# A change to a kernel

A Trainium2 kernel in raw Bass. Each change is traced through the code before it is run; then its result is given, and at the end why.

## The kernel

This version passes the check below.

~~~python
from contextlib import ExitStack
import numpy as np
import concourse.bass as bass
from concourse import mybir
P = 128
OWN = P - 1
D = 256
H = 4
C = D // H
KD = D // P
BATCH = 31
ROWS = 32
VALS = D + H
BIG = float(2.0 ** 100)
LEAKY = 0.2
NORM_EPS = 1e-12
LN_EPS = 1e-5
SUM_EPS = 1e-16
F32 = mybir.dt.float32
BF16 = mybir.dt.bfloat16
I32 = mybir.dt.int32
ALU = mybir.AluOpType
ACT = mybir.ActivationFunctionType
class Shapes:
    def __init__(self, nodes, edges, attrs):
        self.nodes, self.edges, self.attrs = nodes, edges, attrs
        self.tiles = -(-edges // OWN)
        self.blocks = -(-nodes // P)
        self.rows = self.blocks * P
        self.cols = self.tiles * OWN + 1
        self.ka = -(-attrs // 32) * 16
        self.front, self.behind = self.rows - 2, self.rows - 1
        assert nodes <= self.rows - 2
class Lane:
    def __init__(self, sem):
        self.sem, self.count, self.program, self.seen = sem, 0, [], {}
    def _add(self, build, after, sem, step):
        waits = []
        for mark in after:
            if mark is not None and self.seen.get(id(mark[0]), 0) < mark[1]:
                self.seen[id(mark[0])] = mark[1]
                waits.append(mark)
        self.program.append((waits, build, sem, step))
    def do(self, build, after=()):
        self._add(build, after, self.sem, 1)
        self.count += 1
        return self.sem, self.count
    def dma(self, build, slot, after=()):
        self._add(build, after, slot.sem, 16)
        slot.count += 16
        return slot.sem, slot.count
    def hold(self, after):
        self._add(None, after, None, 0)
    def play(self, eng):
        for waits, build, sem, step in self.program:
            for s, value in waits:
                eng.wait_ge(s, value)
            if build is not None:
                build(eng).then_inc(sem, step)
class Slot:
    def __init__(self, sem):
        self.sem, self.count = sem, 0
class Phase:
    def __init__(self, nc, name):
        self.nc, self.name, self.stack = nc, name, ExitStack()
    def __enter__(self):
        self.stack.__enter__()
        self.pe, self.dve, self.act, self.pool, self.sp = (
            Lane(self.sem(n)) for n in ("pe", "dve", "act", "pool", "sp"))
        return self
    def sb(self, name, shape, dtype=F32):
        return self.stack.enter_context(self.nc.sbuf_tensor(f"{self.name}_{name}", shape, dtype))
    def psum(self, name):
        return self.stack.enter_context(self.nc.psum_tensor(f"{self.name}_{name}", [P, 512], F32))
    def sem(self, name):
        return self.stack.enter_context(self.nc.semaphore(f"{self.name}_{name}_done"))
    def slots(self, name, n):
        return [Slot(self.sem(f"{name}{i}")) for i in range(n)]
    def __exit__(self, kind, *rest):
        if kind is None:
            with self.nc.Block() as block:
                for start, lane in ((block.tensor, self.pe), (block.vector, self.dve), (block.scalar, self.act),
                                    (block.gpsimd, self.pool), (block.sync, self.sp)):
                    start(lane.play)
        return self.stack.__exit__(kind, *rest)
def rows_of(table, index):
    return dict(in_=table, in_offset=bass.IndirectOffsetOnAxis(ap=index, axis=0))
def constants(nc, keep, t, s):
    k = {}
    def sb(name, shape, dtype=F32):
        k[name] = keep.enter_context(nc.sbuf_tensor(name, shape, dtype))
        return k[name]
    ident = sb("ident", [P, P])
    slot_of = sb("slot_of", [P, P])
    upto = sb("upto", [P, P])
    run_end = sb("run_end", [P, s.tiles])
    src = sb("src_sb", [P, s.tiles], I32)
    dst = sb("dst_sb", [P, s.tiles], I32)
    weight = sb("weight_sb", [P, s.tiles])
    last_row = sb("last_row", [P, s.blocks], I32)
    has_edge = sb("has_edge", [P, s.blocks])
    groups = -(-s.tiles // P)
    with Phase(nc, "setup") as ph:
        pe, dve, pool, sp = ph.pe, ph.dve, ph.pool, ph.sp
        load = ph.slots("load", 5)
        got_src = sp.dma(lambda e: e.dma_start(src[:], t["src_cols"]), load[0])
        got_dst = sp.dma(lambda e: e.dma_start(dst[:], t["dst_cols"]), load[0])
        got_w = sp.dma(lambda e: e.dma_start(weight[:], t["weight_cols"]), load[0])
        z = pool.do(lambda e: e.memset(ident[:], 0.0))
        m_id = pool.do(lambda e: e.affine_select(
            out=ident[:], in_=ident[:], compare_op=ALU.not_equal, fill=1.0, base=0,
            pattern=[[-1, P]], channel_multiplier=1), [z])
        iota = ph.sb("iota", [P, P])
        m_io = pool.do(lambda e: e.iota(iota[:], pattern=[[1, P]], base=0, channel_multiplier=0,
                                        allow_small_or_imprecise_dtypes=True))
        a = pool.do(lambda e: e.iota(slot_of[:], pattern=[[1, P]], base=0, channel_multiplier=0,
                                     allow_small_or_imprecise_dtypes=True))
        a = pool.do(lambda e: e.memset(slot_of[:, 0:1], float(P - 1)), [a])
        b = pool.do(lambda e: e.memset(upto[:], 1.0))
        b = pool.do(lambda e: e.affine_select(
            out=upto[:], in_=upto[:], compare_op=ALU.is_ge, fill=0.0, base=0,
            pattern=[[1, P]], channel_multiplier=-1), [b])
        b = pool.do(lambda e: e.memset(upto[:, 0:1], 1.0), [b])
        d_int = [ph.sb(f"d_int{i}", [P, P], I32) for i in range(2)]
        d_f = [ph.sb(f"d_f{i}", [P, P]) for i in range(2)]
        same = [ph.sb(f"same{i}", [P, P]) for i in range(2)]
        ends = [ph.sb(f"ends{i}", [P, P]) for i in range(2)]
        turned = ph.psum("turned")
        zero = [dve.do(lambda e, x=x: e.memset(x[:], 0.0)) for x in same + ends]
        same_m = zero[:2]
        copied = [None, None]
        pe_read = [zero[2], zero[3]]
        for g in range(groups):
            n, u = min(P, s.tiles - g * P), g % 2
            m = sp.dma(lambda e, g=g, n=n, u=u: e.dma_start(d_int[u][0:n, :], t["dst_rows"][g * P:g * P + n, :]),
                       load[1 + u], [copied[u]])
            m = copied[u] = dve.do(lambda e, n=n, u=u: e.tensor_copy(d_f[u][0:n, :], d_int[u][0:n, :]), [m, same_m[u]])
            m = same_m[u] = dve.do(lambda e, n=n, u=u: e.tensor_tensor(
                same[u][0:n, 0:P - 1], d_f[u][0:n, 1:P], d_f[u][0:n, 0:P - 1], ALU.is_equal), [m, same_m[u]])
            m = dve.do(lambda e, n=n, u=u: e.tensor_tensor_scan(
                ends[u][0:n, ::-1], same[u][0:n, ::-1], iota[0:n, ::-1], 0.0, ALU.mult, ALU.max),
                [m, m_io, pe_read[u]])
            m = pe_read[u] = pe.do(lambda e, n=n, u=u: e.transpose(
                turned[:, u * P:u * P + n], ends[u][0:n, :], ident[0:n, 0:n]), [m, m_id])
            dve.do(lambda e, g=g, n=n, u=u: e.tensor_copy(
                run_end[:, g * P:g * P + n], turned[:, u * P:u * P + n]), [m])
            pe_read[u] = (dve.sem, dve.count)
        sp.hold([got_src, got_dst, got_w])
    return k
def single_rows(nc, keep, t, s):
    batches = -(-s.tiles // BATCH)
    singles = keep.enter_context(nc.sbuf_tensor("singles", [1, batches, H * ROWS + 1], F32))
    with Phase(nc, "single") as ph:
        dve, sp = ph.dve, ph.sp
        ends = ph.sb("ends", [1, 2, s.tiles], I32)
        endf = ph.sb("endf", [1, 2, s.tiles])
        pen = ph.sb("pen", [1, s.tiles])
        load = ph.slots("load", 1)[0]
        sp.dma(lambda e: e.dma_start(ends[:, 0, :], t["dst_cols"][0:1, :]), load)
        m = sp.dma(lambda e: e.dma_start(ends[:, 1, :], t["dst_cols"][P - 1:P, :]), load)
        z = dve.do(lambda e: e.memset(singles[:], -BIG))
        m = dve.do(lambda e: e.tensor_copy(endf[:], ends[:]), [m])
        m = dve.do(lambda e: e.tensor_tensor(pen[:], endf[:, 0, :], endf[:, 1, :], ALU.not_equal), [m])
        m = dve.do(lambda e: e.tensor_scalar(pen[:], pen[:], -BIG, None, ALU.mult), [m])
        for j in range(batches):
            n = min(BATCH, s.tiles - j * BATCH)
            for h in range(H):
                dve.do(lambda e, j=j, n=n, h=h: e.tensor_copy(
                    singles[:, j, ROWS * h + 1:ROWS * h + 1 + n], pen[:, j * BATCH:j * BATCH + n]), [m, z])
    return singles
class RunSums:
    GROUP = 4
    def __init__(self, ph, k, s, width, table):
        self.ph, self.k, self.s, self.width, self.table = ph, k, s, width, table
        self.mask = ph.sb("run_mask", [P, 3, P])
        self.vals = ph.sb("vals", [P, 3, width])
        self.out = [ph.psum("sum0"), ph.psum("sum1")]
        self.rows = ph.sb("sum_rows", [P, 2, self.GROUP, width])
        self.stores = ph.slots("store", 2)
        self.product, self.evac, self.stored = {}, {}, {}
        self.view = table.rearrange("(t p) c -> p t c", p=P)
    def make_mask(self, i):
        k, u = self.k, i % 3
        return self.ph.dve.do(lambda e: e.scalar_tensor_tensor(
            self.mask[:, u, :], k["slot_of"][:], k["run_end"][:, i:i + 1], k["upto"][:], ALU.is_le, ALU.mult),
            [self.product.get(i - 3)])
    def carry(self, i, after, scale=None):
        act, dve, v = self.ph.act, self.ph.dve, self.vals
        w, u = self.width, i % 3
        if i == 0:
            return dve.do(lambda e: e.memset(v[0:1, u, :], 0.0), after)
        prev = self.out[(i - 1) % 2]
        if scale is None:
            return act.do(lambda e: e.activation(v[0:1, u, :], prev[0:1, 0:w], ACT.Copy),
                          after + [self.product[i - 1]])
        m = dve.do(lambda e: e.tensor_tensor(
            v[0:1, u, 0:D].rearrange("p (h c) -> p h c", h=H), prev[0:1, 0:D].rearrange("p (h c) -> p h c", h=H),
            scale.unsqueeze(2).to_broadcast([1, H, C]), ALU.mult), after + [self.product[i - 1]])
        return dve.do(lambda e: e.tensor_tensor(v[0:1, u, D:w], prev[0:1, D:w], scale, ALU.mult), [m])
    def sum(self, i, after):
        ph, w, u, grp = self.ph, self.width, i % 3, self.GROUP
        out = self.out[i % 2]
        self.product[i] = ph.pe.do(lambda e: e.matmul(
            out[:, 0:w], self.mask[:, u, :], self.vals[:, u, :], start=True, stop=True),
            after + [self.evac.get(i - 2)])
        g, q = i // grp, i % grp
        self.evac[i] = ph.act.do(lambda e: e.activation(
            self.rows[:, g % 2, q, :], out[:, 0:w], ACT.Copy), [self.product[i], self.stored.get(g - 2)])
        if q == grp - 1 or i == self.s.tiles - 1:
            self.stored[g] = ph.sp.dma(lambda e: e.dma_start(
                self.view[:, g * grp:g * grp + q + 1, :], self.rows[:, g % 2, 0:q + 1, :]),
                self.stores[g % 2], [self.evac[i]])
    def finish(self):
        self.ph.sp.hold([(x.sem, x.count) for x in self.stores])
def edge_pass_weighted(nc, k, t, s, table):
    with Phase(nc, "e0") as ph:
        pe, dve, act, pool, sp = ph.pe, ph.dve, ph.act, ph.pool, ph.sp
        NX = 6
        x = ph.sb("x", [P, NX, D])
        got = ph.slots("x", NX)
        sums = RunSums(ph, k, s, D, table)
        ident = k["ident"]
        load = ph.slots("load", 1)[0]
        num = ph.sb("num", [P, s.tiles], I32)
        part = ph.sb("part", [P, s.tiles], I32)
        hi = ph.sb("hi", [P, s.tiles])
        lo = ph.sb("lo", [P, s.tiles])
        iota = ph.sb("iota", [P, P], BF16)
        one_hi = ph.sb("one_hi", [P, 2, s.blocks], BF16)
        one_lo = ph.sb("one_lo", [P, 2, P], BF16)
        count = ph.psum("count")
        m = sp.dma(lambda e: e.dma_start(num[:], t["dst_next_cols"]), load)
        m1 = dve.do(lambda e: e.tensor_scalar(part[:], num[:], P.bit_length() - 1, None, ALU.arith_shift_right), [m])
        m_hi = dve.do(lambda e: e.tensor_copy(hi[:], part[:]), [m1])
        m2 = dve.do(lambda e: e.tensor_scalar(part[:], num[:], P - 1, None, ALU.bitwise_and), [m_hi])
        m_lo = dve.do(lambda e: e.tensor_copy(lo[:], part[:]), [m2])
        m_io = pool.do(lambda e: e.iota(iota[:], pattern=[[1, P]], base=0, channel_multiplier=0,
                                        allow_small_or_imprecise_dtypes=True))
        counted = {}
        weighted, carried = {}, {}
        mask = {}
        for i in range(s.tiles + 2):
            if i < s.tiles:
                u = i % NX
                m_x = pool.dma(lambda e, i=i, u=u: e.indirect_dma_start(
                    out=x[:, u, :], out_offset=None, **rows_of(t["x_rows"], k["src_sb"][:, i:i + 1])),
                    got[u], [weighted.get(i - NX)])
                mask[i] = sums.make_mask(i)
                m = dve.do(lambda e, i=i: e.tensor_scalar(one_lo[:, i % 2, :], iota[:], lo[:, i:i + 1], None, ALU.is_equal),
                           [m_lo, m_io, counted.get(i - 2)])
                m = dve.do(lambda e, i=i: e.tensor_scalar(one_hi[:, i % 2, :], iota[:, 0:s.blocks], hi[:, i:i + 1], None,
                                                          ALU.is_equal), [m_hi, counted.get(i - 2)])
                counted[i] = pe.do(lambda e, i=i: e.matmul(
                    count[0:s.blocks, 0:P], one_hi[:, i % 2, :], one_lo[:, i % 2, :],
                    start=(i == 0), stop=(i == s.tiles - 1)), [m])
                weighted[i] = act.do(lambda e, i=i, u=u: e.activation(
                    sums.vals[:, i % 3, :], x[:, u, :], ACT.Copy, scale=k["weight_sb"][:, i:i + 1]),
                    [m_x, sums.product.get(i - 3)])
                c = sums.carry(i, [weighted[i]])
                sums.sum(i, [mask[i], c])
        sums.finish()
        B = s.blocks
        cnt = ph.sb("cnt", [B, P])
        run = ph.sb("run", [B, P])
        before = ph.sb("before", [B, B])
        has = ph.sb("has", [B, P])
        base = ph.sb("base", [B, 1])
        small = ph.psum("small")
        m_b = pool.do(lambda e: e.memset(before[:], 1.0))
        m_b = pool.do(lambda e: e.affine_select(
            out=before[:], in_=before[:], compare_op=ALU.is_ge, fill=0.0, base=-1,
            pattern=[[1, B]], channel_multiplier=-1), [m_b])
        m = dve.do(lambda e: e.tensor_copy(cnt[:], count[0:B, 0:P]), [counted[s.tiles - 1]])
        m_has = dve.do(lambda e: e.tensor_scalar(has[:], cnt[:], 0.0, None, ALU.is_gt), [m])
        m = dve.do(lambda e: e.tensor_tensor_scan(run[:], cnt[:], cnt[:], 0.0, ALU.add, ALU.bypass), [m])
        m2 = pe.do(lambda e: e.matmul(small[0:B, 0:1], before[:], run[:, P - 1:P], start=True, stop=True), [m, m_b])
        m2 = dve.do(lambda e: e.tensor_copy(base[:], small[0:B, 0:1]), [m2])
        m = dve.do(lambda e: e.tensor_scalar(run[:], run[:], base[:, 0:1], -1.0, ALU.add, ALU.add), [m, m2])
        m = dve.do(lambda e: e.tensor_scalar(run[:], run[:], 0.0, None, ALU.max), [m])
        m = pe.do(lambda e: e.transpose(small[:, 128:128 + B], run[:], ident[0:B, 0:B]), [m, m2])
        m_has = pe.do(lambda e: e.transpose(small[:, 256:256 + B], has[:], ident[0:B, 0:B]), [m_has])
        dve.do(lambda e: e.tensor_copy(k["last_row"][:], small[:, 128:128 + B]), [m_has])
        dve.do(lambda e: e.tensor_copy(k["has_edge"][:], small[:, 256:256 + B]), [m_has])
def edge_pass_attention(nc, name, k, t, s, w_edge, kv_rows, q_rows, singles, table):
    CH = 8
    STEPS = 14
    LAG = BATCH + STEPS
    NV, NKV, NQ, NE = LAG + 4, 6, 6, 3
    ident = k["ident"]
    batches = -(-s.tiles // BATCH)
    T = s.tiles
    with Phase(nc, name) as ph:
        pe, dve, act, pool, sp = ph.pe, ph.dve, ph.act, ph.pool, ph.sp
        sums = RunSums(ph, k, s, VALS, table)
        we = ph.sb("we", [s.ka, 2, D])
        ea = ph.sb("ea", [s.ka, NE, 2, CH * OWN + 1])
        kv = ph.sb("kv", [P, NKV, 2, D])
        q = ph.sb("q", [P, NQ, D])
        kj = ph.sb("kj", [P, 2, D])
        vj = ph.sb("vj", [P, NV, D])
        logit = ph.sb("logit", [P, 2, H, ROWS])
        ex = ph.sb("ex", [P, 2, H, ROWS])
        pe_e = [ph.psum("e0"), ph.psum("e1")]
        flat, back, small = ph.psum("flat"), ph.psum("back"), ph.psum("small")
        d_int = ph.sb("d_int", [P, 2, P], I32)
        d_f = ph.sb("d_f", [P, P])
        pen = ph.sb("pen", [P, 2, P + 1])
        lr = ph.sb("lr", [P, 2, P])
        fw = ph.sb("fw", [P, P])
        mx = ph.sb("mx", [P, P])
        ends = ph.sb("ends", [P, 2])
        RW = H * ROWS
        row_f = ph.sb("row_f", [1, RW + 2])
        row_b = ph.sb("row_b", [1, RW + 2])
        out_f = ph.sb("out_f", [1, RW + 2])
        out_b = ph.sb("out_b", [1, RW + 2])
        old = ph.sb("old", [1, H])
        scale = ph.sb("scale", [1, 2, H])
        got_kv, got_q, got_ea, got_d = (ph.slots(n, c) for n, c in (("kv", NKV), ("q", NQ), ("ea", NE), ("d", 2)))
        w_slot = ph.slots("w", 1)[0]
        got_w = sp.dma(lambda e: e.dma_start(we[:], w_edge), w_slot)
        z0 = dve.do(lambda e: e.memset(logit[:], 0.0))
        z1 = dve.do(lambda e: e.memset(pen[:], 0.0))
        z2 = dve.do(lambda e: e.memset(row_f[:], -BIG))
        z3 = dve.do(lambda e: e.memset(out_f[:], -BIG))
        z4 = dve.do(lambda e: e.memset(out_b[:], -BIG))
        z5 = dve.do(lambda e: e.memset(old[:], -BIG))
        ea_mark, ea_read, e_done = {}, {}, {}
        kj_read, v_written, v_read, dots = {}, {}, {}, {}
        turned, ex_ready, scaled = {}, {}, {}
        st = {}
        pen_read, lr_read, ex_read = {}, {}, {}
        def load_attrs(c):
            n = min(CH, T - c * CH) * OWN + 1
            ea_mark[c] = sp.dma(lambda e: e.dma_start(
                ea[:, c % NE, :, 0:n], t["attr_cols"][:, :, c * CH * OWN:c * CH * OWN + n]),
                got_ea[c % NE], [ea_read.get(c - NE)])
        def gather(i):
            u, w = i % NKV, i % NQ
            st["kv", i] = pool.dma(lambda e: e.indirect_dma_start(
                out=kv[:, u, :, :].rearrange("p a d -> p (a d)"), out_offset=None,
                **rows_of(kv_rows, k["src_sb"][:, i:i + 1])), got_kv[u], [v_written.get(i - NKV), kj_read.get(i - NKV)])
            st["q", i] = pool.dma(lambda e: e.indirect_dma_start(
                out=q[:, w, :], out_offset=None, **rows_of(q_rows, k["dst_sb"][:, i:i + 1])),
                got_q[w], [dots.get(i - NQ)])
        def logits(i):
            c, off = i // CH, (i % CH) * OWN
            for a in range(2):
                m = pe.do(lambda e, a=a: e.matmul(
                    pe_e[i % 2][:, 0:D], ea[:, c % NE, a, off:off + P], we[:, a, :], start=(a == 0), stop=(a == 1)),
                    [ea_mark[c], got_w, v_written.get(i - 2), kj_read.get(i - 2)])
            ea_read[c] = m
            j, r = i // BATCH, i % BATCH + 1
            mk = kj_read[i] = dve.do(lambda e: e.tensor_tensor(
                kj[:, i % 2, :], kv[:, i % NKV, 0, :], pe_e[i % 2][:, 0:D], ALU.add), [st["kv", i], m, dots.get(i - 2)])
            v_written[i] = dve.do(lambda e: e.tensor_tensor(
                vj[:, i % NV, :], kv[:, i % NKV, 1, :], pe_e[i % 2][:, 0:D], ALU.add), [v_read.get(i - NV)])
            for h in range(H):
                hs = slice(h * C, h * C + C)
                m = dve.do(lambda e, h=h, hs=hs: e.tensor_tensor_reduce(
                    kj[:, i % 2, hs], kj[:, i % 2, hs], q[:, i % NQ, hs], 1.0, 0.0, ALU.mult, ALU.add,
                    logit[:, j % 2, h, r:r + 1]), [mk, st["q", i], z0, turned.get(j - 2)])
            dots[i] = m
        def penalties(j):
            n = min(BATCH, T - j * BATCH)
            for h in range(H):
                m = sp.dma(lambda e, h=h: e.dma_start(
                    d_int[ROWS * h + 1:ROWS * h + 1 + n, j % 2, :], t["dst_rows"][j * BATCH:j * BATCH + n, :]),
                    got_d[j % 2], [st.get(("d", j - 2)), st["dz"]])
            m = st["d", j] = dve.do(lambda e: e.tensor_copy(d_f[:], d_int[:, j % 2, :]), [m, st.get(("ne", j - 1))])
            m = st["ne", j] = dve.do(lambda e: e.tensor_tensor(
                pen[:, j % 2, 1:P], d_f[:, 1:P], d_f[:, 0:P - 1], ALU.not_equal), [m, z1, pen_read.get(j - 2)])
            st["pen", j] = dve.do(lambda e: e.tensor_scalar(
                pen[:, j % 2, 1:P], pen[:, j % 2, 1:P], -BIG, None, ALU.mult), [m])
        st["dz"] = dve.do(lambda e: e.memset(d_int[:], 0))
        def forward(out, data, j, initial, after):
            return dve.do(lambda e: e.tensor_tensor_scan(
                out[:], pen[:, j % 2, 0:P], data, initial, ALU.add, ALU.max), after)
        def backward(out, data, j, initial, after):
            return dve.do(lambda e: e.tensor_tensor_scan(
                out[:, ::-1], pen[:, j % 2, 1:P + 1][:, ::-1], data[:, ::-1], initial, ALU.add, ALU.max), after)
        def setup_step(j, step):
            n = min(BATCH, T - j * BATCH)
            last = j * BATCH + n - 1
            lrj = lr[:, j % 2, :]
            if step == 0:
                m = turned[j] = pe.do(lambda e: e.transpose(
                    flat[:, 0:P], logit[:, j % 2, :, :].rearrange("p h r -> p (h r)"), ident[:]),
                    [dots[last], st.get("lr")])
                st["lr"] = act.do(lambda e: e.activation(
                    lrj, flat[:, 0:P], ACT.Copy, scale=1.0 / float(np.sqrt(C))), [m, lr_read.get(j - 2)])
            elif step == 1:
                m = forward(fw, lrj, j, -BIG, [st["lr"], st["pen", j], st.get("mx")])
                st["mx0"] = backward(mx, fw[:], j, -BIG, [m, st.get("exd"), st.get("edge_rows")])
            elif step == 2:
                m = pe.do(lambda e: e.transpose(small[0:1, 0:RW], mx[:, P - 1:P], ident[:]), [st["mx0"], st.get("small")])
                st["firsts"] = pe.do(lambda e: e.transpose(small[0:1, RW:2 * RW], mx[:, 0:1], ident[:]), [m])
            elif step == 3:
                both = []
                z = [z2, dve.do(lambda e: e.memset(row_b[:], -BIG), [st.get("outs")])]
                for row, at in ((row_f, 0), (row_b, RW)):
                    both.append(dve.do(lambda e, row=row, at=at: e.tensor_copy(
                        row[:, 1:1 + RW].rearrange("p (h r) -> p h r", h=H)[:, :, 1:1 + n],
                        small[0:1, at:at + RW].rearrange("p (h r) -> p h r", h=H)[:, :, 1:1 + n]),
                        [st["firsts"], st.get("outs"), st.get("old"), *z]))
                both.append(dve.do(lambda e: e.tensor_tensor_scan(
                    out_f[:, 1:1 + RW], singles[:, j, 0:RW], row_f[:, 1:1 + RW], -BIG, ALU.add, ALU.max),
                    [*both, z3, st.get("across")]))
                st["outs"] = dve.do(lambda e: e.tensor_tensor_scan(
                    out_b[:, 1:2 + RW][:, ::-1], singles[:, j, :][:, ::-1], row_b[:, 1:2 + RW][:, ::-1], -BIG,
                    ALU.add, ALU.max), [*both, z4])
                st["fs"] = both[-1]
            elif step == 4:
                m = pe.do(lambda e: e.transpose(back[:, P:P + 1], out_f[0:1, 0:RW], ident[0:1, 0:1]),
                          [st["outs"], st["fs"], st.get("ends"), st.get("exc")])
                st["across"] = pe.do(lambda e: e.transpose(back[:, P + 1:P + 2], out_b[0:1, 2:2 + RW], ident[0:1, 0:1]), [m])
            elif step == 5:
                st["ends"] = dve.do(lambda e: e.tensor_copy(ends[:], back[:, P:P + 2]), [st["across"], st.get("mx")])
                m = forward(fw, lrj, j, ends[:, 0:1], [st["ends"], st["mx0"]])
                st["mx"] = pen_read[j] = backward(mx, fw[:], j, ends[:, 1:2], [m, st["firsts"]])
            elif step == 6:
                m = st["exd"] = lr_read[j] = dve.do(
                    lambda e: e.tensor_tensor(lrj, lrj, mx[:], ALU.subtract), [st["mx"]])
                lr_read[j] = st["exp"] = act.do(lambda e: e.activation(lrj, lrj, ACT.Exp), [m])
                m = pe.do(lambda e: e.transpose(small[0:1, 0:RW], mx[:, 0:1], ident[:]), [st["mx"], *[st["outs"]]])
                st["edge_rows"] = pe.do(lambda e: e.transpose(small[0:1, RW:2 * RW], mx[:, P - 1:P], ident[:]), [m])
            elif step == 7:
                m = pe.do(lambda e: e.transpose(back[:, 0:P], lrj, ident[:]), [st["exp"], st.get("exc"), st["ends"]])
                lr_read[j] = m
                st["exc"] = ex_ready[j] = act.do(lambda e: e.activation(
                    ex[:, j % 2, :, :].rearrange("p h r -> p (h r)"), back[:, 0:P], ACT.Copy), [m, ex_read.get(j - 2)])
                first = small[0:1, 0:RW].rearrange("p (h r) -> p h r", h=H)[:, :, 1]
                final = small[0:1, RW:2 * RW].rearrange("p (h r) -> p h r", h=H)[:, :, n]
                m = dve.do(lambda e: e.tensor_tensor(scale[:, j % 2, :], old[:], first, ALU.subtract),
                           [st["edge_rows"], z5, scaled.get(j - 2), st.get("old")])
                st["scale", j] = act.do(lambda e: e.activation(scale[:, j % 2, :], scale[:, j % 2, :], ACT.Exp), [m])
                m = dve.do(lambda e: e.tensor_copy(old[:], final), [m])
                st["small"] = st["old"] = dve.do(lambda e: e.tensor_copy(
                    row_f[:, 1:1 + RW].rearrange("p (h r) -> p h r", h=H)[:, :, 0], final), [m, st["fs"]])
        def weigh_and_sum(i):
            j, r, u = i // BATCH, i % BATCH + 1, i % 3
            ww = ex[:, j % 2, :, r]
            m_mask = sums.make_mask(i)
            m_v = v_read[i] = dve.do(lambda e: e.tensor_tensor(
                sums.vals[:, u, 0:D].rearrange("p (h c) -> p h c", h=H),
                vj[:, i % NV, :].rearrange("p (h c) -> p h c", h=H),
                ww.unsqueeze(2).to_broadcast([P, H, C]), ALU.mult),
                [ex_ready[j], v_written[i], sums.product.get(i - 3)])
            m_w = act.do(lambda e: e.activation(sums.vals[:, u, D:VALS], ww, ACT.Copy), [sums.product.get(i - 3), ex_ready[j]])
            ex_read[j] = m_w
            if r == 1 and i > 0:
                m_c = scaled[j] = sums.carry(i, [m_v, m_w, st["scale", j]], scale=scale[:, j % 2, :])
            else:
                m_c = sums.carry(i, [m_v, m_w])
            ex_read[j] = m_c if r == 1 else m_w
            sums.sum(i, [m_mask, m_v, m_w, m_c])
        for c in range(NE - 1):
            load_attrs(c)
        todo, begin = {}, 0
        for j in range(batches):
            begin = max(min(T, (j + 1) * BATCH), begin + 8)
            for step in range(8):
                todo.setdefault(begin + step, []).append((j, step))
        AHEAD = 4
        for i in range(AHEAD):
            gather(i)
        for i in range(T + LAG):
            if i < T:
                if i % CH == 0 and i // CH + NE - 1 < -(-T // CH):
                    load_attrs(i // CH + NE - 1)
                if i % BATCH == 0:
                    penalties(i // BATCH)
                if i + AHEAD < T:
                    gather(i + AHEAD)
                logits(i)
            for j, step in todo.get(i, ()):
                setup_step(j, step)
            if 0 <= i - LAG < T:
                weigh_and_sum(i - LAG)
        sums.finish()
class NodeTools:
    def __init__(self, ph, k):
        self.ph, self.k = ph, k
        self.stats = ph.sb("stats", [P, 2, 6])
        self.mv = ph.sb("mv", [P, 2, 2])
        self.rs = ph.sb("rs", [P, 2])
        self.eps = ph.sb("eps", [P, 1])
        self.eps_ok = ph.dve.do(lambda e: e.memset(self.eps[:], LN_EPS))
        self.read = {}
    def layernorm(self, b, out, x, after):
        dve, act, u = self.ph.dve, self.ph.act, b % 2
        m = dve.do(lambda e: e.bn_stats(self.stats[:, u, :], x), [*after, self.read.get(b - 2)])
        m1 = dve.do(lambda e: e.bn_aggr(self.mv[:, u, :], self.stats[:, u, :]), [m])
        m = act.do(lambda e: e.activation(self.rs[:, u:u + 1], self.mv[:, u, 1:2], ACT.Sqrt, bias=self.eps[:, 0:1]),
                   [m1, self.eps_ok])
        m = dve.do(lambda e: e.reciprocal(self.rs[:, u:u + 1], self.rs[:, u:u + 1]), [m])
        self.read[b] = dve.do(lambda e: e.tensor_scalar(
            out, x, self.mv[:, u, 0:1], self.rs[:, u:u + 1], ALU.subtract, ALU.mult), [m, m1])
        return self.read[b]
class Turn:
    def __init__(self, ph, k, name):
        self.ph, self.k = ph, k
        self.psum = ph.psum(f"{name}_turn")
        self.cols = ph.sb(f"{name}_cols", [P, 2, KD, P])
        self.copied, self.used = {}, {}
    def __call__(self, b, x, after):
        ph, u = self.ph, b % 2
        for a in range(KD):
            m = ph.pe.do(lambda e, a=a: e.transpose(
                self.psum[:, a * P:(a + 1) * P], x[:, a * P:(a + 1) * P], self.k["ident"][:]),
                [*after, self.copied.get(b - 1)])
        self.copied[b] = ph.act.do(lambda e: e.activation(
            self.cols[:, u, :, :].rearrange("p a n -> p (a n)"), self.psum[:, 0:KD * P], ACT.Copy),
            [m, self.used.get(b - 2)])
        return self.copied[b]
class Project:
    def __init__(self, ph, k, s, t, conv, turn, tables):
        self.ph, self.turn, self.tables = ph, turn, tables
        self.w = ph.sb("w_proj", [P, KD, 4 * D])
        self.bias = ph.sb("b_proj", [P, 4 * D])
        self.psum = [ph.psum("proj0"), ph.psum("proj1")]
        self.rows = ph.sb("proj_rows", [P, 2, 4 * D])
        self.stores = ph.slots("proj", 2)
        load = ph.slots("proj_w", 1)[0]
        ph.sp.dma(lambda e: e.dma_start(self.w[:], t[f"w_proj{conv}"]), load)
        self.got = ph.sp.dma(lambda e: e.dma_start(self.bias[:], t[f"b_proj{conv}"].to_broadcast([P, 4 * D])), load)
        self.added, self.stored = {}, {}
    def __call__(self, b, cols_ready):
        ph, u = self.ph, b % 2
        kv, qs = self.tables
        for half in range(2):
            cs = slice(half * 2 * D, (half + 1) * 2 * D)
            for a in range(KD):
                m = ph.pe.do(lambda e, a=a, cs=cs, half=half: e.matmul(
                    self.psum[half][:, 0:2 * D], self.turn.cols[:, u, a, :], self.w[:, a, cs],
                    start=(a == 0), stop=(a == KD - 1)), [cols_ready, self.got, self.added.get((b - 1, half))])
            self.turn.used[b] = m
            self.added[b, half] = ph.dve.do(lambda e, cs=cs, half=half: e.tensor_tensor(
                self.rows[:, u, cs], self.psum[half][:, 0:2 * D], self.bias[:, cs], ALU.add),
                [m, self.stored.get(b - 2)])
        r = slice(b * P, (b + 1) * P)
        ph.sp.dma(lambda e: e.dma_start(kv[r, :], self.rows[:, u, 0:2 * D]), self.stores[u], [self.added[b, 0]])
        ph.sp.dma(lambda e: e.dma_start(qs[0][r, :], self.rows[:, u, 2 * D:3 * D]), self.stores[u], [self.added[b, 1]])
        self.stored[b] = ph.sp.dma(lambda e: e.dma_start(qs[1][r, :], self.rows[:, u, 3 * D:4 * D]), self.stores[u])
    def finish(self):
        self.ph.sp.hold([(x.sem, x.count) for x in self.stores])
def gather_sums(ph, k, s, width, table, n=3):
    buf = ph.sb("agg", [P, n, width])
    slots = ph.slots("agg", n)
    marks, read = {}, {}
    def fetch(b):
        if b < s.blocks:
            marks[b] = ph.pool.dma(lambda e: e.indirect_dma_start(
                out=buf[:, b % n, :], out_offset=None, **rows_of(table, k["last_row"][:, b:b + 1])),
                slots[b % n], [read.get(b - n)])
    return buf, marks, read, fetch
def node_pass_resnorm(nc, k, t, s, sums_table, x1_table, tables):
    with Phase(nc, "n0") as ph:
        pe, dve, act, sp = ph.pe, ph.dve, ph.act, ph.sp
        tools = NodeTools(ph, k)
        agg, agg_got, agg_read, fetch = gather_sums(ph, k, s, D, sums_table)
        w12 = ph.sb("w12", [P, 2, KD, D])
        bias = ph.sb("bias", [P, 2, D])
        NX = 4
        x = ph.sb("x", [P, NX, D])
        xt = ph.sb("xt", [P, NX, KD, P])
        y = ph.sb("y", [P, 2, D])
        nb = ph.sb("nb", [P, 2, D])
        o = ph.sb("o", [P, 2, D])
        o2 = ph.sb("o2", [P, 2, D])
        x1 = ph.sb("x1", [P, 3, D])
        ss = ph.sb("ss", [P, 2])
        lin = [ph.psum("lin0"), ph.psum("lin1")]
        turn_y, turn_x = Turn(ph, k, "y"), Turn(ph, k, "x")
        project = Project(ph, k, s, t, 1, turn_x, tables)
        load_w = ph.slots("w", 1)[0]
        sp.dma(lambda e: e.dma_start(w12[:, 0, :, :], t["w1"]), load_w)
        sp.dma(lambda e: e.dma_start(w12[:, 1, :, :], t["w2"]), load_w)
        sp.dma(lambda e: e.dma_start(bias[:, 0, :], t["b1"].to_broadcast([P, D])), load_w)
        m_w = sp.dma(lambda e: e.dma_start(bias[:, 1, :], t["b2"].to_broadcast([P, D])), load_w)
        m_bias = dve.do(lambda e: e.tensor_tensor(bias[:, 0, :], bias[:, 0, :], bias[:, 1, :], ALU.add), [m_w])
        got_x, stores = ph.slots("x", NX), ph.slots("x1", 3)
        x_mark, x_read, lin_read, lin_done, x1_done, x1_stored, o_read = {}, {}, {}, {}, {}, {}, {}
        def load(b):
            if b < s.blocks:
                u = b % NX
                sp.dma(lambda e: e.dma_start(x[:, u, :], t["x_rows"][b * P:(b + 1) * P, :]), got_x[u],
                       [x_read.get(b - NX), lin_done.get(b - NX)])
                x_mark[b] = sp.dma(lambda e: e.dma_start(xt[:, u, :, :], t["x_cols"][:, :, b * P:(b + 1) * P]), got_x[u])
                fetch(b)
        def first(b):
            u, v = b % 2, b % 3
            m = dve.do(lambda e: e.tensor_scalar(nb[:, u, :], agg[:, v, :], k["has_edge"][:, b:b + 1], None, ALU.mult),
                       [agg_got[b]])
            agg_read[b] = m
            m1 = dve.do(lambda e: e.tensor_tensor(y[:, u, :], nb[:, u, :], x[:, b % NX, :], ALU.mult), [m, x_mark[b], turn_y.copied.get(b - 2)])
            m1 = dve.do(lambda e: e.tensor_tensor(y[:, u, :], y[:, u, :], nb[:, u, :], ALU.add), [m1])
            cols = turn_y(b, y[:, u, :], [m1])
            for a in range(KD):
                pe.do(lambda e, a=a: e.matmul(lin[u][:, 0:D], xt[:, b % NX, a, :], w12[:, 0, a, :], start=(a == 0), stop=False),
                      [x_mark[b], m_w, lin_read.get(b - 2)])
            for a in range(KD):
                m = pe.do(lambda e, a=a: e.matmul(lin[u][:, 0:D], turn_y.cols[:, u, a, :], w12[:, 1, a, :],
                                                  start=False, stop=(a == KD - 1)), [cols])
            lin_done[b] = turn_y.used[b] = m
        def second(b):
            u, v = b % 2, b % 3
            m = lin_read[b] = dve.do(lambda e: e.tensor_tensor(o[:, u, :], lin[u][:, 0:D], bias[:, 0, :], ALU.add),
                                     [lin_done[b], m_bias, o_read.get(b - 2)])
            m = dve.do(lambda e: e.scalar_tensor_tensor(
                o2[:, u, :], o[:, u, :], LEAKY, o[:, u, :], ALU.mult, ALU.max), [m, o_read.get(b - 2)])
            q = act.do(lambda e: e.activation(o[:, u, :], o2[:, u, :], ACT.Square, accum_out=ss[:, u:u + 1]), [m])
            q = act.do(lambda e: e.activation(ss[:, u:u + 1], ss[:, u:u + 1], ACT.Sqrt), [q])
            q = dve.do(lambda e: e.tensor_scalar(ss[:, u:u + 1], ss[:, u:u + 1], NORM_EPS, None, ALU.max), [q])
            q = dve.do(lambda e: e.reciprocal(ss[:, u:u + 1], ss[:, u:u + 1]), [q])
            m = x_read[b] = dve.do(lambda e: e.scalar_tensor_tensor(
                o[:, u, :], o2[:, u, :], ss[:, u:u + 1], x[:, b % NX, :], ALU.mult, ALU.add), [q])
            m = x1_done[b] = o_read[b] = tools.layernorm(b, x1[:, v, :], o[:, u, :], [m, x1_stored.get(b - 3), turn_x.copied.get(b - 3)])
            x1_stored[b] = sp.dma(lambda e: e.dma_start(x1_table[b * P:(b + 1) * P, :], x1[:, v, :]), stores[v], [m])
        for b in range(2):
            load(b)
        for b in range(s.blocks + 2):
            load(b + 2)
            if b < s.blocks:
                first(b)
            if 0 <= b - 1 < s.blocks:
                second(b - 1)
            if 0 <= b - 2:
                project(b - 2, turn_x(b - 2, x1[:, (b - 2) % 3, :], [x1_done[b - 2]]))
        project.finish()
        sp.hold([(x.sem, x.count) for x in stores])
def conv_rows(ph, k, s, sums_table, skip_table):
    agg, agg_got, agg_read, fetch = gather_sums(ph, k, s, VALS, sums_table)
    skip = ph.sb("skip", [P, 3, D])
    got = ph.slots("skip", 3)
    rec = ph.sb("rec", [P, 2, H])
    rows = ph.sb("rows", [P, 2, D])
    marks, read, used = {}, {}, {}
    def load(b):
        if b < s.blocks:
            fetch(b)
            marks[b] = ph.sp.dma(lambda e: e.dma_start(skip[:, b % 3, :], skip_table[b * P:(b + 1) * P, :]),
                                 got[b % 3], [read.get(b - 3)])
    def rows_ready(b):
        dve, u, v = ph.dve, b % 2, b % 3
        m = dve.do(lambda e: e.tensor_scalar(rec[:, u, :], agg[:, v, D:VALS], SUM_EPS, None, ALU.add), [agg_got[b]])
        m = dve.do(lambda e: e.reciprocal(rec[:, u, :], rec[:, u, :]), [m])
        m = dve.do(lambda e: e.tensor_scalar(rec[:, u, :], rec[:, u, :], k["has_edge"][:, b:b + 1], None, ALU.mult), [m])
        m = agg_read[b] = dve.do(lambda e: e.tensor_tensor(
            rows[:, u, :].rearrange("p (h c) -> p h c", h=H), agg[:, v, 0:D].rearrange("p (h c) -> p h c", h=H),
            rec[:, u, :].unsqueeze(2).to_broadcast([P, H, C]), ALU.mult), [m, used.get(b - 2)])
        m = read[b] = dve.do(lambda e: e.tensor_tensor(rows[:, u, :], rows[:, u, :], skip[:, v, :], ALU.add), [m, marks[b]])
        return m
    return load, rows, rows_ready, used
def node_pass_hidden(nc, k, t, s, sums_table, skip_table, tables):
    with Phase(nc, "n1") as ph:
        load, rows, rows_ready, used = conv_rows(ph, k, s, sums_table, skip_table)
        turn = Turn(ph, k, "h")
        project = Project(ph, k, s, t, 2, turn, tables)
        done = {}
        for b in range(2):
            load(b)
        for b in range(s.blocks + 1):
            load(b + 2)
            if b < s.blocks:
                m = rows_ready(b)
                done[b] = ph.dve.do(lambda e, b=b: e.tensor_scalar(
                    rows[:, b % 2, :], rows[:, b % 2, :], 0.0, None, ALU.max), [m])
            if b >= 1:
                used[b - 1] = turn(b - 1, rows[:, (b - 1) % 2, :], [done[b - 1]])
                project(b - 1, used[b - 1])
        project.finish()
def node_pass_last(nc, k, t, s, sums_table, skip_table, x1_table, out):
    with Phase(nc, "n2") as ph:
        tools = NodeTools(ph, k)
        load, rows, rows_ready, used = conv_rows(ph, k, s, sums_table, skip_table)
        x1 = ph.sb("x1", [P, 3, D])
        y = ph.sb("y", [P, 2, D])
        got, stores = ph.slots("x1", 3), ph.slots("out", 2)
        marks, read, stored = {}, {}, {}
        def load_all(b):
            load(b)
            if b < s.blocks:
                marks[b] = ph.sp.dma(lambda e: e.dma_start(x1[:, b % 3, :], x1_table[b * P:(b + 1) * P, :]),
                                     got[b % 3], [read.get(b - 3)])
        for b in range(2):
            load_all(b)
        for b in range(s.blocks):
            load_all(b + 2)
            u, n = b % 2, min(P, s.nodes - b * P)
            m = rows_ready(b)
            m = read[b] = ph.dve.do(lambda e, b=b, u=u: e.tensor_tensor(
                rows[:, u, :], rows[:, u, :], x1[:, b % 3, :], ALU.add), [m, marks[b]])
            m = used[b] = tools.layernorm(b, y[:, u, :], rows[:, u, :], [m, stored.get(b - 2)])
            stored[b] = ph.sp.dma(lambda e, b=b, u=u, n=n: e.dma_start(out[b * P:b * P + n, :], y[0:n, u, :]),
                                  stores[u], [m])
        ph.sp.hold([(x.sem, x.count) for x in stores])
def build(nc, t, s, out):
    def scratch(name, shape):
        return nc.dram_tensor(name, shape, F32, kind="Internal").ap()
    slots = s.tiles * P
    sums0 = scratch("sums0", [slots, D])
    sums = [scratch(f"sums{c}", [slots, VALS]) for c in (1, 2)]
    x1 = scratch("x1_rows", [s.rows, D])
    kv = [scratch(f"kv{c}", [s.rows, 2 * D]) for c in (1, 2)]
    q = [scratch(f"q{c}", [s.rows, D]) for c in (1, 2)]
    skip = [scratch(f"skip{c}", [s.rows, D]) for c in (1, 2)]
    with ExitStack() as keep:
        k = constants(nc, keep, t, s)
        singles = single_rows(nc, keep, t, s)
        edge_pass_weighted(nc, k, t, s, sums0)
        node_pass_resnorm(nc, k, t, s, sums0, x1, (kv[0], (q[0], skip[0])))
        edge_pass_attention(nc, "e1", k, t, s, t["w_edge1"], kv[0], q[0], singles, sums[0])
        node_pass_hidden(nc, k, t, s, sums[0], skip[0], (kv[1], (q[1], skip[1])))
        edge_pass_attention(nc, "e2", k, t, s, t["w_edge2"], kv[1], q[1], singles, sums[1])
        node_pass_last(nc, k, t, s, sums[1], skip[1], x1, out)
def lay_out(x, src, dst, edge_attr_194, edge_weight, L0_gnn_W1, L0_gnn_b1, L0_gnn_W2, L0_gnn_b2, **conv):
    n, e, f = x.shape[0], src.shape[0], edge_attr_194.shape[1]
    s = Shapes(n, e, f)
    def slots(a, front, behind):
        line = np.full(s.cols, behind, a.dtype)
        line[0], line[1:1 + e] = front, a
        return np.ascontiguousarray(line[np.arange(s.tiles)[:, None] * OWN + np.arange(P)[None, :]])
    def halves(w, rows):
        full = np.zeros((rows * -(-w.shape[0] // rows), w.shape[1]), w.dtype)
        full[:w.shape[0]] = w
        return np.ascontiguousarray(full.reshape(-1, rows, w.shape[1]).transpose(1, 0, 2))
    dst_rows = slots(dst, s.front, s.behind)
    dst_next = dst_rows.copy()
    dst_next[:, 0] = dst_rows[:, 1]
    x_rows = np.zeros((s.rows, x.shape[1]), x.dtype)
    x_rows[:n] = x
    attr = np.zeros((2 * s.ka, s.cols), edge_attr_194.dtype)
    attr[:f, 1:1 + e] = edge_attr_194.T
    t = {
        "dst_rows": dst_rows,
        "dst_cols": np.ascontiguousarray(dst_rows.T),
        "dst_next_cols": np.ascontiguousarray(dst_next.T),
        "src_cols": np.ascontiguousarray(slots(src, 0, 0).T),
        "weight_cols": np.ascontiguousarray(slots(edge_weight, 0, 0).T),
        "x_rows": x_rows,
        "x_cols": halves(x_rows.T, P),
        "attr_cols": np.ascontiguousarray(attr.reshape(2, s.ka, s.cols).transpose(1, 0, 2)),
        "w1": halves(L0_gnn_W1.T, P), "w2": halves(L0_gnn_W2.T, P),
        "b1": L0_gnn_b1[None, :], "b2": L0_gnn_b2[None, :],
    }
    for c in (1, 2):
        g = lambda name: conv[f"L1_gnn_{name}{c}"]
        t[f"w_proj{c}"] = halves(np.concatenate([g("Wk"), g("Wv"), g("Wq"), g("Ws")], axis=1), P)
        t[f"b_proj{c}"] = np.concatenate([g("bk"), g("bv"), g("bq"), g("bs")])[None, :]
        t[f"w_edge{c}"] = halves(g("We"), s.ka)
    return s, {name: np.ascontiguousarray(a) for name, a in t.items()}
def kernel(**inputs):
    import concourse.bacc as _bacc
    from concourse.bass_utils import run_bass_kernel_spmd as _run
    s, arrays = lay_out(**{name: np.asarray(a) for name, a in inputs.items()})
    nc = _bacc.Bacc("TRN2", target_bir_lowering=False, num_devices=1)
    t = {name: nc.dram_tensor(name, a.shape, mybir.dt.from_np(a.dtype), kind="ExternalInput").ap()
         for name, a in arrays.items()}
    out = nc.dram_tensor("out", (s.nodes, D), F32, kind="ExternalOutput").ap()
    build(nc, t, s, out)
    r = _run(nc, [arrays], core_ids=[0])
    return r.results[0]["out"]
~~~

## The check

Each version is built for the chip and then run in the instruction-level simulator with its race detector on. The run must end, and the outputs must be finite and agree with the reference within bounds. A version can fail by a data race, a semaphore race, a deadlock, NaN or inf, wrong values, a read of memory that it has not written, or a refusal by the build. The simulator fills memory that was never written with NaN and refuses most reads of bytes that still belong to an earlier tile.

## Change 1, to the kernel above

~~~diff
--- before.py
+++ after.py
@@ -170,23 +170,24 @@
     return singles
 class RunSums:
     GROUP = 4
+    RING = 4
     def __init__(self, ph, k, s, width, table):
         self.ph, self.k, self.s, self.width, self.table = ph, k, s, width, table
-        self.mask = ph.sb("run_mask", [P, 3, P])
-        self.vals = ph.sb("vals", [P, 3, width])
+        self.mask = ph.sb("run_mask", [P, self.RING, P])
+        self.vals = ph.sb("vals", [P, self.RING, width])
         self.out = [ph.psum("sum0"), ph.psum("sum1")]
         self.rows = ph.sb("sum_rows", [P, 2, self.GROUP, width])
         self.stores = ph.slots("store", 2)
         self.product, self.evac, self.stored = {}, {}, {}
         self.view = table.rearrange("(t p) c -> p t c", p=P)
     def make_mask(self, i):
-        k, u = self.k, i % 3
+        k, u = self.k, i % self.RING
         return self.ph.dve.do(lambda e: e.scalar_tensor_tensor(
             self.mask[:, u, :], k["slot_of"][:], k["run_end"][:, i:i + 1], k["upto"][:], ALU.is_le, ALU.mult),
-            [self.product.get(i - 3)])
+            [self.product.get(i - self.RING)])
     def carry(self, i, after, scale=None):
         act, dve, v = self.ph.act, self.ph.dve, self.vals
-        w, u = self.width, i % 3
+        w, u = self.width, i % self.RING
         if i == 0:
             return dve.do(lambda e: e.memset(v[0:1, u, :], 0.0), after)
         prev = self.out[(i - 1) % 2]
@@ -198,11 +199,13 @@
             scale.unsqueeze(2).to_broadcast([1, H, C]), ALU.mult), after + [self.product[i - 1]])
         return dve.do(lambda e: e.tensor_tensor(v[0:1, u, D:w], prev[0:1, D:w], scale, ALU.mult), [m])
     def sum(self, i, after):
-        ph, w, u, grp = self.ph, self.width, i % 3, self.GROUP
+        ph, w, u = self.ph, self.width, i % self.RING
         out = self.out[i % 2]
         self.product[i] = ph.pe.do(lambda e: e.matmul(
             out[:, 0:w], self.mask[:, u, :], self.vals[:, u, :], start=True, stop=True),
             after + [self.evac.get(i - 2)])
+    def keep(self, i):
+        ph, w, grp, out = self.ph, self.width, self.GROUP, self.out[i % 2]
         g, q = i // grp, i % grp
         self.evac[i] = ph.act.do(lambda e: e.activation(
             self.rows[:, g % 2, q, :], out[:, 0:w], ACT.Copy), [self.product[i], self.stored.get(g - 2)])
@@ -239,6 +242,7 @@
         counted = {}
         weighted, carried = {}, {}
         mask = {}
+        R = sums.RING
         for i in range(s.tiles + 2):
             if i < s.tiles:
                 u = i % NX
@@ -253,11 +257,14 @@
                 counted[i] = pe.do(lambda e, i=i: e.matmul(
                     count[0:s.blocks, 0:P], one_hi[:, i % 2, :], one_lo[:, i % 2, :],
                     start=(i == 0), stop=(i == s.tiles - 1)), [m])
-                weighted[i] = act.do(lambda e, i=i, u=u: e.activation(
-                    sums.vals[:, i % 3, :], x[:, u, :], ACT.Copy, scale=k["weight_sb"][:, i:i + 1]),
-                    [m_x, sums.product.get(i - 3)])
-                c = sums.carry(i, [weighted[i]])
-                sums.sum(i, [mask[i], c])
+                weighted[i] = dve.do(lambda e, i=i, u=u: e.tensor_scalar(
+                    sums.vals[:, i % R, :], x[:, u, :], k["weight_sb"][:, i:i + 1], None, ALU.mult),
+                    [m_x, sums.product.get(i - R)])
+            if 0 <= i - 1 < s.tiles:
+                c = sums.carry(i - 1, [weighted[i - 1]])
+                sums.sum(i - 1, [mask[i - 1], c])
+            if 0 <= i - 2:
+                sums.keep(i - 2)
         sums.finish()
         B = s.blocks
         cnt = ph.sb("cnt", [B, P])
@@ -343,14 +350,16 @@
             st["q", i] = pool.dma(lambda e: e.indirect_dma_start(
                 out=q[:, w, :], out_offset=None, **rows_of(q_rows, k["dst_sb"][:, i:i + 1])),
                 got_q[w], [dots.get(i - NQ)])
-        def logits(i):
+        edge_done = {}
+        def edge_product(i):
             c, off = i // CH, (i % CH) * OWN
             for a in range(2):
                 m = pe.do(lambda e, a=a: e.matmul(
                     pe_e[i % 2][:, 0:D], ea[:, c % NE, a, off:off + P], we[:, a, :], start=(a == 0), stop=(a == 1)),
                     [ea_mark[c], got_w, v_written.get(i - 2), kj_read.get(i - 2)])
-            ea_read[c] = m
-            j, r = i // BATCH, i % BATCH + 1
+            ea_read[c] = edge_done[i] = m
+        def logits(i):
+            m, j, r = edge_done[i], i // BATCH, i % BATCH + 1
             mk = kj_read[i] = dve.do(lambda e: e.tensor_tensor(
                 kj[:, i % 2, :], kv[:, i % NKV, 0, :], pe_e[i % 2][:, 0:D], ALU.add), [st["kv", i], m, dots.get(i - 2)])
             v_written[i] = dve.do(lambda e: e.tensor_tensor(
@@ -437,23 +446,25 @@
                 m = dve.do(lambda e: e.tensor_copy(old[:], final), [m])
                 st["small"] = st["old"] = dve.do(lambda e: e.tensor_copy(
                     row_f[:, 1:1 + RW].rearrange("p (h r) -> p h r", h=H)[:, :, 0], final), [m, st["fs"]])
-        def weigh_and_sum(i):
-            j, r, u = i // BATCH, i % BATCH + 1, i % 3
+        m_mask, m_w = {}, {}
+        def weigh(i):
+            j, r, u = i // BATCH, i % BATCH + 1, i % sums.RING
             ww = ex[:, j % 2, :, r]
-            m_mask = sums.make_mask(i)
-            m_v = v_read[i] = dve.do(lambda e: e.tensor_tensor(
+            m_mask[i] = sums.make_mask(i)
+            v_read[i] = dve.do(lambda e: e.tensor_tensor(
                 sums.vals[:, u, 0:D].rearrange("p (h c) -> p h c", h=H),
                 vj[:, i % NV, :].rearrange("p (h c) -> p h c", h=H),
                 ww.unsqueeze(2).to_broadcast([P, H, C]), ALU.mult),
-                [ex_ready[j], v_written[i], sums.product.get(i - 3)])
-            m_w = act.do(lambda e: e.activation(sums.vals[:, u, D:VALS], ww, ACT.Copy), [sums.product.get(i - 3), ex_ready[j]])
-            ex_read[j] = m_w
-            if r == 1 and i > 0:
-                m_c = scaled[j] = sums.carry(i, [m_v, m_w, st["scale", j]], scale=scale[:, j % 2, :])
+                [ex_ready[j], v_written[i], sums.product.get(i - sums.RING)])
+            m_w[i] = ex_read[j] = act.do(lambda e: e.activation(
+                sums.vals[:, u, D:VALS], ww, ACT.Copy), [sums.product.get(i - sums.RING), v_read[i]])
+        def sum_up(i):
+            j = i // BATCH
+            if i % BATCH == 0 and i > 0:
+                m = scaled[j] = sums.carry(i, [v_read[i], m_w[i], st["scale", j]], scale=scale[:, j % 2, :])
             else:
-                m_c = sums.carry(i, [m_v, m_w])
-            ex_read[j] = m_c if r == 1 else m_w
-            sums.sum(i, [m_mask, m_v, m_w, m_c])
+                m = sums.carry(i, [v_read[i], m_w[i]])
+            sums.sum(i, [m_mask[i], m])
         for c in range(NE - 1):
             load_attrs(c)
         todo, begin = {}, 0
@@ -464,7 +475,8 @@
         AHEAD = 4
         for i in range(AHEAD):
             gather(i)
-        for i in range(T + LAG):
+        edge_product(0)
+        for i in range(T + LAG + 2):
             if i < T:
                 if i % CH == 0 and i // CH + NE - 1 < -(-T // CH):
                     load_attrs(i // CH + NE - 1)
@@ -472,11 +484,17 @@
                     penalties(i // BATCH)
                 if i + AHEAD < T:
                     gather(i + AHEAD)
+                if i + 1 < T:
+                    edge_product(i + 1)
                 logits(i)
             for j, step in todo.get(i, ()):
                 setup_step(j, step)
             if 0 <= i - LAG < T:
-                weigh_and_sum(i - LAG)
+                weigh(i - LAG)
+            if 0 <= i - LAG - 1 < T:
+                sum_up(i - LAG - 1)
+            if 0 <= i - LAG - 2:
+                sums.keep(i - LAG - 2)
         sums.finish()
 class NodeTools:
     def __init__(self, ph, k):
~~~

### Trace

**1. The diff, hunk by hunk.**
- `RunSums`: `RING = 4`; `mask` and `vals` get four slots; the mask waits on `product(i-4)`.
- `sum` is split: the matmul into `out[i % 2]` stays; the ScalarE evacuation and the store move to `keep`.
- Phase e0: `R = sums.RING`.
- Phase e0 loop: `weighted` moves to VectorE; carry and sum run one trip late, keep two trips late.
- `logits` is split: `edge_product(i)` holds the matmuls into `pe_e[i % 2]` and sets `ea_read[c]`.
- `weigh_and_sum` becomes `weigh` and `sum_up`; wait lists shrink; `ex_read[j] = m_w[i]`.
- `edge_product(0)` runs before the loop, which gains two trips.
- `edge_product(i + 1)` precedes `logits(i)`; weigh, sum_up, keep sit at lags 45, 46, 47 (`LAG = 31 + 14`).

**2. Marks looked up with `.get`.** A mark not yet recorded gives no wait. In e0, trip i traces weighted(i), carry(i-1), sum(i-1), keep(i-2). `weighted(i)` and `make_mask(i)` ask for `product(i-4)`, recorded in trip i-3. `sum(i-1)` asks for `evac(i-3)`, recorded in trip i-1. `keep(i-2)` indexes `product[i-2]`, recorded in trip i-1. The last trip, i = tiles+1, runs keep(tiles-1), which issues the final store. The attention loop has the same spacing, and its last trip T+46 runs keep(T-1). Every lookup finds its mark.

**3. Operand legality.** `tensor_scalar(vals, x, weight_sb[:, i:i+1], None, ALU.mult)` is fp32 in SBUF with a pointer scalar, legal on VectorE. The gather into slot `i % 6` still waits on `weighted.get(i - NX)`. SBUF grows by 512 B plus at most 1040 B per partition.

**4. PSUM banks `sum0`, `sum1` in e0.** ScalarE order: carry(1), evac(0), carry(2), evac(1), and so on. carry(k) and evac(k-1) both read `out[(k-1) % 2]` on ScalarE, so no second engine is in that bank. Can product(k+1) overwrite it early? It waits on `evac(k-1)`. It also waits on carry(k+1), which on the ScalarE semaphore counts after carry(k). Both readers are done before the write.

**5. `vals` and `mask` in e0.** carry(k) writes row 0 after `weighted[k]`. product(k) waits on carry(k) and `mask[k]`, so it follows weighted(k) through the carry. For k = 0 the VectorE memset waits on `weighted[0]`. Slot `k % 4` is rewritten by weighted(k+4) only after product(k). `rows` is still guarded by `stored.get(g - 2)`.

**6. The scaled carry in attention.** For k = 31, carry(31) runs on VectorE and reads `out[0]`, written by product(30). Its waits are `v_read[31]`, `m_w[31]`, `st["scale", 1]`, `product[30]`. evac(30) reads the same bank on ScalarE. The Trainium skill, "PSUM — Partial Sum Buffer", states that a ScalarE read and a VectorE read of one bank and quadrant at once collide.
- Before the change, ScalarE ran evac(30) and then `m_w` of tile 31, and carry(31) waited on that `m_w`. The reads were ordered.
- After the change, trip 76 traces weigh(31), sum_up(30), keep(29). Trip 77 traces weigh(32), sum_up(31), keep(30).
- ScalarE order is m_w(31), carry(30), evac(29), m_w(32), evac(30). So `m_w[31]` precedes evac(30) and no longer covers it.
- evac(30) waits on `product[30]` and `stored.get(5)`. The ScalarE queue has also waited for `v_read[32]` through m_w(32).
- VectorE order is mask(32), `v_read[32]`, then the two instructions of carry(31). `v_read[32]` precedes them, so it does not place evac(30) after the carry.

Both engines are released by product(30) and `v_read[32]` and then read bank `sum0`, partition 0 included, with nothing between them. This recurs at every batch boundary. It is a bank conflict of two reads.

**7. `pe_e` banks.** In trip i, `edge_product(i+1)` waits on `v_written(i-1)` and `kj_read(i-1)`, both recorded in trip i-1. It writes bank `(i+1) % 2` while VectorE reads bank `i % 2`. `logits(i)` waits on `edge_done[i]`, and these banks are clean.

**8. The `ea` ring, NE = 3, CH = 8.** `load_attrs(c)` writes slot `c % 3` after `ea_read.get(c - 3)`. At i = 8 it loads chunk 3 into slot 0 and waits on `ea_read[0]`. Tile 7 is the last reader of chunk 0; `edge_product(7)` was traced in trip 6 and left its mark there. `edge_product(8)` in trip 7 set `ea_read[1]` and used `ea_mark[1]`, preloaded. `edge_product(16)` in trip 15 needs `ea_mark[2]`, recorded at i = 0. The ring holds.

**9. The `vj` ring, NV = 49.** `v_written(i)` waits on `v_read(i-49)`, traced in trip i-4. That mark is present.

**10. `ex` and its dropped waits.** `m_w[i]` lost `ex_ready[j]` but waits on `v_read[i]`, which waits on it. Setup step 7 of batch j overwrites `ex[:, j % 2]` after `ex_read.get(j - 2)`. For j = 2, begin is 93 and step 7 falls in trip 100. weigh(30) fell in trip 75, so `ex_read[0]` is m_w(30), which follows `v_read[30]`. Near the end, the last batch J may begin 8 after batch J-1, at 31J+8, with step 7 at 31J+15. The last weigh of batch J-2 is at 31(J-1)-1+45 = 31J+13, which is earlier. The first weigh of batch J is at 31J+45, after its step 7, at most 31J+38.

**11. `scale`.** Step 7 of batch j waits on `scaled.get(j - 2)`, now recorded at trip 31(j-2)+46 = 31j-16, before 31j+15. carry(31j) at trip 31j+46 precedes step 7 of batch j+2.

**12. product(i) in attention.** The list shrank to `[m_mask[i], m]`. The carry `m` waits on `v_read[i]` and `m_w[i]` in all three branches; in the scaled branch the returned instruction waits on the first. Does product(32) overwrite `out[0]` under carry(31)? It waits on carry(32), which waits on `product[31]`, which waits on carry(31). It also waits on evac(30). The write is ordered after both readers.

**13. Deadlock.** Every wait names a mark traced earlier, so trace order is a valid schedule and no cycle forms.

**14. Weighing.** All write-against-read pairs close. One fault stays open: the VectorE carry(31) and the ScalarE evac(30) read bank `sum0` unordered, where the earlier `m_w` wait had separated them. The preloads of chunks 0 and 1 and the lag of 45 suit more than 31 tiles, so the boundary is expected to be reached in phase e1. The Trainium skill does not say how the race detector treats two reads. The printed lines show an unordered bank conflict, and the forecast is a failure there, at the first batch boundary of e1.

Verdict before the run: it fails with a data race (chance of passing: 42 in 100).

### Result

The version failed with a data race.

~~~text
PsumBankConflict: PSUM bank conflict (core 0): Activation READ(e1_sum0) and the earlier DVE READ(e1_sum0) both use PSUM bank 0, partitions 0-31, and nothing orders them: the earlier instruction is DVE instruction #4885 and engine Activation is only synchronized with DVE instructions through #4884.
Prior Instruction I-25537 : DVE TensorTensor wait:S[e1_pe_done]>=203 out=[dt.float32@e1_vals_set+780:[[1040, 1], [1, 256]]] in=[dt.float32@e1_sum0_set:[[512, 1], [1, 256]], dt.float32@e1_scale_set+4:[[8, 1], [1, 4], [0, 64]]] op=AluOpType.mult  update:S[e1_dve_done]++1
Current Instruction I-35327 : ACT Activation wait:S[e1_pe_done]>=203 out=[dt.float32@e1_sum_rows_set+1560:[[2080, 128], [1, 260]]] in=[dt.float32@e1_sum0_set:[[512, 128], [1, 260]], 0, 1, 0] func=ActivationFunctionType.Copy  update:S[e1_act_done]++1
~~~

## Trying a fix

Step 6 found this: `e1_vals_set+780` is slot 3, carry(31), and `e1_sum_rows_set+1560` is evac(30). DVE #4885 is the first instruction of the scaled carry; the repair must make evac(30) wait for the second.

~~~diff
--- before.py
+++ after.py
@@ -179,5 +179,5 @@
         self.rows = ph.sb("sum_rows", [P, 2, self.GROUP, width])
         self.stores = ph.slots("store", 2)
-        self.product, self.evac, self.stored = {}, {}, {}
+        self.product, self.evac, self.stored, self.taken = {}, {}, {}, {}
         self.view = table.rearrange("(t p) c -> p t c", p=P)
     def make_mask(self, i):
@@ -198,5 +198,6 @@
             v[0:1, u, 0:D].rearrange("p (h c) -> p h c", h=H), prev[0:1, 0:D].rearrange("p (h c) -> p h c", h=H),
             scale.unsqueeze(2).to_broadcast([1, H, C]), ALU.mult), after + [self.product[i - 1]])
-        return dve.do(lambda e: e.tensor_tensor(v[0:1, u, D:w], prev[0:1, D:w], scale, ALU.mult), [m])
+        self.taken[i] = dve.do(lambda e: e.tensor_tensor(v[0:1, u, D:w], prev[0:1, D:w], scale, ALU.mult), [m])
+        return self.taken[i]
     def sum(self, i, after):
         ph, w, u = self.ph, self.width, i % self.RING
@@ -209,5 +210,6 @@
         g, q = i // grp, i % grp
         self.evac[i] = ph.act.do(lambda e: e.activation(
-            self.rows[:, g % 2, q, :], out[:, 0:w], ACT.Copy), [self.product[i], self.stored.get(g - 2)])
+            self.rows[:, g % 2, q, :], out[:, 0:w], ACT.Copy),
+            [self.product[i], self.stored.get(g - 2), self.taken.get(i + 1)])
         if q == grp - 1 or i == self.s.tiles - 1:
             self.stored[g] = ph.sp.dma(lambda e: e.dma_start(
~~~

Trip 77 traces `sum_up(31)` before `keep(30)`, so `taken.get(31)` finds its mark and orders both VectorE reads before the ScalarE read, at every batch boundary and in e2 too. The new wait could only deadlock if carry(31) needed later ScalarE work; it needs `m_w[31]` and the scale, both earlier. No memory is added. A fault hidden behind this one remains possible, but the other banks recount as ordered, so a pass is likely. Chance of passing: 90 in 100.

The patched version passed the check.

The run confirms that the wait on `self.taken` clears the conflict; the patched version was not run on a chip. It cures the fault and keeps the ring, the delayed `keep` and the early `edge_product`. It gives up any overlap of evac(30) and later ScalarE work with carry(31). The forecast's "it needs `m_w[31]` and the scale" leaves out `product[30]`, whose ScalarE inputs, carry(30) and evac(28), are also earlier. Its "the repair must make evac(30) wait for the second" is too strict: with `keep(30)` traced before `sum_up(31)`, a wait of carry(31) on evac(30) would order the two reads as well (not run).

## Why change 1 failed

The deciding rule stands in the message and in the Trainium skill, "PSUM — Partial Sum Buffer": two engines may not access one bank and quadrant at once, two reads included. That page reports a collision error and wrong read data on trn2, so on a chip these reads could go wrong whenever they overlap (not run). Before the change the carry's wait on `m_w` covered evac(30), because ScalarE had issued it first.

The trace in hindsight. Step 6 decided it: it gave the orders of trips 76 and 77 and named the pair that the run reported. Step 14 held two open doubts. The tile count is not printed, so reaching the first batch boundary was a guess from the preloads; the run reached tile 31 in phase e1. How the race detector treats two reads was also open; it reports them as a bank conflict. The patched version keeps the rings and lags that steps 7 to 12 closed, which a simulator pass does not settle for the chip.

To carry over. When a PSUM evacuation is moved later in its engine's queue, list every engine that reads the bank, rare branches included, and check whether a wait on some unrelated later instruction of that queue was what kept the readers apart. A ScalarE read and a VectorE read of one bank and quadrant need an order.
